# A change to a kernel

A Trainium2 kernel in raw Bass. Each change is traced through the code before it is run; then its result is given, and at the end why.

## The inputs

From the reference program:

~~~python
kernel_name = 'mk_xattn_ffn_d1_seqx_r4_f78b94'
~~~

The reference program's inputs, by name, type and shape:

~~~text
x: float32 [4, 512, 256]
ctx_1024: float32 [4, 1024, 256]
mask_BxS2_ik0: int32 [4, 1024]
L0_xattn_w_q: float32 [256, 256]
L0_xattn_w_k: float32 [256, 256]
L0_xattn_w_v: float32 [256, 256]
L0_xattn_w_o: float32 [256, 256]
L0_ffn_ln1_weight: float32 [256]
L0_ffn_ln1_bias: float32 [256]
L0_ffn_ln2_weight: float32 [256]
L0_ffn_ln2_bias: float32 [256]
L0_ffn_qkv_weight: float32 [384, 256]
L0_ffn_proj_weight: float32 [256, 256]
L0_ffn_router_weight: float32 [8, 256]
L0_ffn_moe_w1: float32 [8, 256, 512]
L0_ffn_moe_w2: float32 [8, 512, 256]
~~~

## The kernel

This version passes the check below. Parts that the changes do not touch are left out, as marked.

~~~python
import numpy as np
import concourse.bass as bass
from concourse import mybir
from contextlib import ExitStack
F32 = mybir.dt.float32
F32R = mybir.dt.float32r
BF16 = mybir.dt.bfloat16
I32 = mybir.dt.int32
ALU = mybir.AluOpType
ACT = mybir.ActivationFunctionType
AX = mybir.AxisListType
P = 128
B, SQ, SK, D = 4, 512, 1024, 256
H, DK = 16, 16
KC = D // P
QT, KT = SQ // P, SK // P
NT = B * QT
EPS = 1e-5
MASKED = -10000.0
PAIRS = 4
UNITS = 2 * B
QUADS = 2 * UNITS
GROUPS = QUADS * KT
R_MASK = 3 * DK
R_MAX = R_MASK + 1
R_ALL = R_MAX + 2
HALF = 64
LEAD = 3
GROUP_STEPS = (("score", 0), ("jobs", slice(0, 1)), ("score", 1), ("score", 2), ("weigh", 0), ("jobs", slice(1, 2)),
               ("score", 3), ("jobs", slice(2, None)))
def attention_order():
    def maxes(quad):
        return [("max", quad, hp, qt, kh) for hp in range(2) for qt in range(QT) for kh in range(2)] + [("nm", quad), ("mxt", quad)]
    before = [("rate", 0), ("xn", 0), ("w", "q"), ("c", 0, 1), ("w", "k"), ("xT", 0), ("k", 0, 1, 0), ("k", 0, 1, 1), ("rope", 0, 1), ("c", 0, 0),
              ("q", 0, 0), ("q", 0, 1), ("rope", 0, 2), ("k", 0, 0, 0), ("k", 0, 0, 1), ("rope", 0, 0), ("w", "v"), ("w", "o"), ("rate", 1)]
    before += [("v", 0, g, n) for g in range(2) for n in range(2)] + maxes(0)
    timed = []
    for quad in range(1, QUADS):
        first, last = max(8 * (quad - 1) - LEAD, 0), 8 * quad - LEAD
        todo = maxes(quad)
        timed += [(first + (last - first) * n / len(todo), j) for n, j in enumerate(todo)]
    for t in range(1, B):
        g = 32 * (t - 1)
        c = g if t == 1 else g - 6
        timed += [(c, ("c", t, 0)), (c + 4, ("c", t, 1)), (g + 1, ("k", t, 0, 0)), (g + 2, ("k", t, 0, 1)), (g + 2, ("rope", t, 0)),
                  (g + 6, ("k", t, 1, 0)), (g + 7, ("k", t, 1, 1)), (g + 7, ("rope", t, 1)),
                  (g + 5.5, ("xn", t)), (g + 8, ("xT", t)), (g + 10.5, ("q", t, 0)), (g + 11.5, ("q", t, 1)), (g + 11.5, ("rope", t, 2))]
        timed += [(g + 18 + 2 * n, ("v", t, n // 2, n % 2)) for n in range(4)]
    for quad in range(QUADS - 1):
        timed.append((8 * quad + 9.3, ("out", quad)))
    for b in range(B - 1):
        g = 32 * b + 32
        timed += [(g + 2.5, ("oT", b)), (g + 3.4, ("oP", b, 0)), (g + 4.2, ("oP", b, 1))]
    timed.sort(key=lambda x: x[0])
    places = [[j for t, j in timed if int(t) == g] for g in range(GROUPS)]
    after = [("out", QUADS - 1), ("oT", B - 1), ("oP", B - 1, 0), ("oP", B - 1, 1)]
    order = before + [j for now in places for j in now] + after
    index = {j: n for n, j in enumerate(order)}
    assert len(index) == len(timed) + len(before) + len(after)
    for b in range(1, B):
        assert index[("xT", b)] < index[("out", 4 * (b - 1))]
        assert b < 2 or index[("oT", b - 2)] < index[("xn", b)] and index[("oP", b - 2, 1)] < index[("xT", b)]
        assert index[("q", b, 1)] < index.get(("oT", b - 1), len(order))
        assert all(index[("v", b - 1, g, 1)] < index[("c", b, g)] for g in range(2))
    return order, index, before, places, after
def cross_attention(nc, ctx, io, xt, wide, narrow, values):
    order, index, before, places, after = attention_order()
    def sb(name, shape, dt=F32):
        return ctx.enter_context(nc.sbuf_tensor(name, shape, dt))
    def sem(name):
        return ctx.enter_context(nc.semaphore(name))
    ident = sb("ident", [P, P])
    w_hi = {w: sb(f"w{w}_hi", [P, KC, D], F32R) for w in "qkvo"}
    w_lo = {w: sb(f"w{w}_lo", [P, KC, D], F32R) for w in "qkvo"}
    tab = sb("tab", [P, 2, 2, 512])
    mask_i = sb("mask_i", [B * KT, P], I32)
    mask_s = sb("mask_s", [B * KT, P])
    keep = [sb(f"keep{i}", [P, 512]) for i in range(2)]
    stats = sb("stats", [P, NT, 6])
    mv = sb("mv", [P, NT, 2])
    varc = sb("varc", [P, NT])
    std = sb("std", [P, NT])
    rstd = sb("rstd", [P, NT])
    xT_hi = sb("xT_hi", [P, KC, SQ], F32R)
    xT_lo = sb("xT_lo", [P, KC, SQ], F32R)
    craw = sb("craw", [P, KC, 512])
    c_hi = [sb(f"c_hi{i}", [P, KC, 512], F32R) for i in range(2)]
    c_lo = [sb(f"c_lo{i}", [P, KC, 512], F32R) for i in range(2)]
    turn_a = [sb(f"turn_a{i}", [P, 2, 512]) for i in range(2)]
    turn_b = [sb(f"turn_b{i}", [P, 2, 512]) for i in range(2)]
    qst = [sb(f"qst{i}", [P, PAIRS, SQ], F32R) for i in range(3)]
    kst = [sb(f"kst{i}", [P, PAIRS, SK], F32R) for i in range(3)]
    mx = [sb(f"mx{i}", [P, QT, 2, 2, 2]) for i in range(2)]
    nm = sb("nm", [P, QT, 2, 2])
    mh = [sb(f"mh{i}", [P, QT, 2, 2, 2], F32R) for i in range(2)]
    mxp = sb("mxp", [8, SQ])
    vaug = [sb(f"vaug{i}", [P, KT, H, DK + 1]) for i in range(2)]
    NP = 8
    probs = sb("probs", [P, NP, SQ])
    wraw = {w: probs[:, n, :].rearrange("p (k d) -> p k d", k=KC) for n, w in enumerate("qkvo")}
    turn_a.append(probs[:, 4:6, :])
    turn_b.append(probs[:, 6:8, :])
    outT = sb("outT", [P, SQ])
    ones = outT[0:2, :]
    rec = sb("rec", [P, 16])
# ... lines 106 to 108 left out
    q_dram = nc.dram_tensor("q_pieces", [B, 3, 2, P, SQ], F32, kind="Internal").ap()
    k_dram = nc.dram_tensor("k_pieces", [B, R_MAX, H, SK], F32, kind="Internal").ap()
# ... lines 111 to 123 left out
    dve_step, pool_step = sem("dve_step"), sem("pool_step")
    pe_done, dve_done, act_done, pool_done = sem("pe_done"), sem("dve_done"), sem("act_done"), sem("pool_done")
    score_ready, exp_done, pv_done, outT_set = sem("score_ready"), sem("exp_done"), sem("pv_done"), sem("outT_set")
    BY_DVE = {("rope", 0, 2), ("rope", 0, 0)}
    def turned_by_dve(j):
        return ("rope", j[1], 2 if j[0] == "q" else j[2]) in BY_DVE
    def on_pe(j):
        return j[0] in ("xT", "q", "k", "v", "max", "mxt", "out", "oT", "oP")
    def on_act(j):
        return j[0] in ("w", "xT", "v", "mxt", "oT") or (j[0] in ("q", "k") and not turned_by_dve(j))
    def lo_by_pool(j):
        return j[0] == "c" and j[1] > 0 or j in (("w", "v"), ("w", "o"))
    def on_dve(j):
        return j[0] in ("xn", "xT", "max", "nm", "out", "oT", "oP") or j in (("c", 0, 0), ("c", 0, 1)) or j in BY_DVE or (j[0] in ("q", "k") and turned_by_dve(j)) or (j[0] == "w" and not lo_by_pool(j))
    def on_pool(j):
        return lo_by_pool(j) or (j[0] == "rope" and j not in BY_DVE)
    def counted(mine):
        n, out = 0, {}
        for j in order:
            if mine(j):
                n += 1
                out[j] = n
        return out
    pe_no, act_no, dve_no, pool_no = counted(on_pe), counted(on_act), counted(on_dve), counted(on_pool)
    def in_ring(j):
        return j[0] in ("q", "k", "v", "mxt", "score")
    ring = [j for j in before if in_ring(j)]
    for g in range(GROUPS):
        for what, n in GROUP_STEPS:
            ring += [("score", 4 * g + n)] if what == "score" else [j for j in places[g][n] if in_ring(j)] if what == "jobs" else []
    ring_no = {j: n for n, j in enumerate(ring)}
    wide_no = counted(lambda j: on_pe(j) and not in_ring(j))
    wide_jobs = list(wide_no)
    def by_pe(j):
        return pe_done, pe_no[j]
    def by_act(j):
        return act_done, act_no[j]
    def by_dve(j):
        return dve_done, dve_no[j]
    def by_pool(j):
        return pool_done, pool_no[j]
    def by_splitter(j):
        return by_pool(j) if lo_by_pool(j) else by_dve(j)
    def by_turner(j):
        return by_dve(j) if j in BY_DVE else by_pool(j)
    def slot_of(j):
        return narrow[ring_no[j] % 3][:, :] if in_ring(j) else wide[wide_no[j] % 2]
    def emptied(j):
        if j[0] == "score":
            return exp_done, j[1] + 1
        return by_act(j) if in_ring(j) and not (j[0] in ("q", "k") and turned_by_dve(j)) else by_dve(j)
    def slot_emptied(j):
        if in_ring(j):
            return emptied(ring[ring_no[j] - 3]) if ring_no[j] >= 3 else None
        return emptied(wide_jobs[wide_no[j] - 3]) if wide_no[j] >= 3 else None
    def last_before(j, kinds):
        return next((i for i in reversed(order[:index[j]]) if i[0] in kinds), None)
    blocks = [j for j in order if j[0] == "rope"]
    in_sets = [j for j in blocks if j != ("rope", 0, 2)]
    def set_of(b, part):
        return 2 if (b, part) == (0, 2) else in_sets.index(("rope", b, part)) % 2
    def sets_stored(j):
        i = set_of(*j[1:])
        return turned_out[i], 48 * (1 if i == 2 else in_sets.index(j) // 2 + 1)
    def set_before(j):
        return in_sets[in_sets.index(j) - 2] if j in in_sets[2:] else None
    c_blocks = [(j[1], j[2]) for j in order if j[0] == "c" and j[1:] != (0, 0)]
    k_blocks = [j for j in blocks if j[2] < 2]
    def kept(j):
        n = k_blocks.index(j)
        return keep_in[n % 2], 16 * (n // 2 + 1)
    block = ctx.enter_context(nc.Block())
    @block.sync
    def _(sp):
        def load_x(b):
            sp.dma_start(xt[:, QT * b:QT * b + QT, :],
                         io["x"][SQ * b:SQ * b + SQ, :].rearrange("(t p) d -> p t d", p=P)).then_inc(x_in[b], 16)
        def load_context(b, g):
            n = c_blocks.index((b, g))
            if n > 0:
                sp.wait_ge(*by_splitter(("c", *c_blocks[n - 1])))
            sp.dma_start(craw[:, :, :], io["ctxT"][:, SK * b + 512 * g:SK * b + 512 * g + 512].rearrange("(k p) t -> p k t", p=P)).then_inc(c_in, 16)
        def load_keep(b, g):
            n = k_blocks.index(("rope", b, g))
            if n >= 2:
                sp.wait_ge(*by_turner(k_blocks[n - 2]))
            sp.dma_start(keep[n % 2][:, :].bitcast(I32), io["mask"].rearrange("(b k) p -> b (k p)", b=B)[b:b + 1, 512 * g:512 * g + 512].to_broadcast([P, 512])).then_inc(keep_in[n % 2], 16)
        def store_turned(b, part):
            sp.wait_ge(*by_turner(("rope", b, part)))
            i = set_of(b, part)
            for n, src in enumerate((turn_a, turn_a, turn_b) if part == 2 else (turn_a, turn_b, turn_a)):
                if part == 2:
                    dst = q_dram[b, n].rearrange("e p t -> p e t")
                else:
                    dst = k_dram[b, DK * n:DK * n + DK, :, 512 * part:512 * part + 512].rearrange("(e d) h t -> (d h) e t", e=2)
                sp.dma_start(dst, src[i][:, :, :]).then_inc(turned_out[i], 16)
        def stored(b, part):
            sp.wait_ge(*sets_stored(("rope", b, part)))
        def load_stack(u):
# ... lines 223 to 226 left out
            k = k_dram[b].rearrange("r (c i h) t -> c i r h t", c=2, i=2)[c]
            for heads in ((slice(0, 2), slice(2, PAIRS)) if u == 0 else (slice(0, PAIRS),)):
                landed = quad_in if u == 0 and heads.start == 0 else stack_in[u % 3]
                stored(b, 2)
                for i in range(2):
                    sp.dma_start(qst[u % 3][HALF * i:HALF * i + R_MASK, heads, :].bitcast(F32), q[i][:, heads, :]).then_inc(landed, 16)
                stored(b, 0)
                stored(b, 1)
                if c == 0:
                    sp.wait_ge(shut_out[b], 16)
                for i in range(2):
                    sp.dma_start(kst[u % 3][HALF * i:HALF * i + R_MAX, heads, :].bitcast(F32), k[i][:, heads, :]).then_inc(landed, 16)
        def load_table(half):
            sp.dma_start(tab[:, half, :, :], io["tab"][:, half]).then_inc(tab_in[half], 16)
        def load_max_rows(quad):
            u, h = quad // 2, 2 * (quad % 2)
            sp.wait_ge(*by_act(("mxt", quad)))
            for i in range(2):
                r = HALF * i
                sp.dma_start(qst[u % 3][r + R_MAX:r + R_ALL, h:h + 2, :].rearrange("a h t -> a (h t)").bitcast(F32),
                             mxp[4 * i:4 * i + 4, :]).then_inc(maxrow_in[quad % 2], 16)
# ... lines 248 to 314 left out
    def lower(engine, lo, raw, hi):
        return engine.tensor_tensor(lo[:, :, :], raw[:, :, :], hi[:, :, :].bitcast(F32), ALU.subtract)
    @block.gpsimd
    def _(pool):
        steps = [0]
        def step(ins):
            steps[0] += 1
            ins.then_inc(pool_step, 1)
        def settle():
            pool.wait_ge(pool_step, steps[0])
        nc.gpsimd.memset(ones, 1.0).then_inc(ones_set, 1)
        pool.wait_ge(ones_set, 1)
        for i in range(3):
            for r in (0, HALF):
                pool.dma_start(qst[i][r + R_MASK:r + R_MAX, :, :].bitcast(F32),
                               ones[0:1, :].unsqueeze(1).to_broadcast([1, PAIRS, 512])).then_inc(ones_in, 16)
                pool.dma_start(kst[i][r + R_MAX:r + R_ALL, :, :].rearrange("r h (a n) -> r (h a) n", n=512).bitcast(F32),
                               ones.unsqueeze(1).to_broadcast([2, 2 * PAIRS, 512])).then_inc(ones_in, 16)
        for i in range(2):
            nc.gpsimd.memset(vaug[i][:, :, :, DK:DK + 1], 1.0).then_inc(values_prepared, 1)
        for j in order:
            if not on_pool(j):
                continue
            if j[0] == "c":
                b, g = j[1:]
                pool.wait_ge(c_in, 16 * (c_blocks.index((b, g)) + 1))
                pool.wait_ge(*by_pe(("v", b - 1, g, 1)))
                step(nc.gpsimd.tensor_copy(c_hi[g][:, :, :], craw[:, :, :]))
                settle()
                lower(nc.gpsimd, c_lo[j[2]], craw, c_hi[j[2]]).then_inc(pool_done, 1)
            elif j[0] == "w":
                pool.wait_ge(*by_act(j))
                lower(nc.gpsimd, w_lo[j[1]], wraw[j[1]], w_hi[j[1]]).then_inc(pool_done, 1)
            else:
                b, part = j[1:]
                pool.wait_ge(*by_act(("q", b, 1) if part == 2 else ("k", b, part, 1)))
                pool.wait_ge(tab_in[part % 2], 16)
                if part < 2:
                    pool.wait_ge(*kept(j))
                turn(nc.gpsimd, step, settle, b, part).then_inc(pool_done, 1)
    @block.scalar
    def _(act):
        def load_weight(w):
            act.dma_start(wraw[w], io["w" + w].rearrange("(k p) n -> p k n", p=P)).then_inc(w_in[w], 16)
# ... lines 359 to 361 left out
        for w in "vo":
            load_weight(w)
        def job(j):
            kind = j[0]
            if kind == "rate":
                tiles = slice(0, QT) if j[1] == 0 else slice(QT, NT)
                act.wait_ge(var_set, j[1] + 1)
                nc.scalar.activation(std[:, tiles], varc[:, tiles], ACT.Sqrt).then_inc(std_set, 1)
            if not on_act(j):
                return
            if kind == "w":
                act.wait_ge(w_in[j[1]], 16)
                nc.scalar.activation(w_hi[j[1]][:, :, :], wraw[j[1]], ACT.Copy).then_inc(act_done, 1)
                return
            act.wait_ge(*by_pe(j))
            slot = slot_of(j)
            if kind in ("xT", "oT"):
                before_it = last_before(j, ("q", "oP"))
                if before_it is not None:
                    act.wait_ge(*by_pe(before_it))
                dst, src = xT_hi[:, :, :], slot[:, :, :]
            elif kind in ("q", "k"):
                b, part, eo = (j[1], 2, j[2]) if kind == "q" else j[1:]
                block_of = ("rope", b, part)
                if set_before(block_of):
                    act.wait_ge(*sets_stored(set_before(block_of)))
                dst, src = turn_a[set_of(b, part)][:, eo, :], slot
            elif kind == "v":
                b, g, n = j[1:]
                if b < 2:
                    act.wait_ge(values_prepared, 3)
                else:
                    act.wait_ge(pv_done, 32 * (b - 1))
                kt = 4 * g + 2 * n
                dst, src = vaug[b % 2][:, kt:kt + 2, :, 0:DK], slot.rearrange("p (k h d) -> p k h d", k=2, h=H)
            else:
                quad = j[1]
                if quad > 0:
                    act.wait_ge(maxrow_in[(quad - 1) % 2], 32 * ((quad - 1) // 2 + 1))
                dst, src = mxp[:, :], slot[0:8, :]
            nc.scalar.activation(dst, src, ACT.Copy).then_inc(act_done, 1)
        def exponential(g, hq):
            n = 4 * g + hq
            act.wait_ge(score_ready, n + 1)
            if n >= NP:
                act.wait_ge(pv_done, (n - NP) // 4 + 1)
            nc.scalar.activation(probs[:, n % NP, :], narrow[ring_no["score", n] % 3][:, :], ACT.Exp, scale=DK ** -0.5).then_inc(exp_done, 1)
        def take_out(quad):
            act.wait_ge(pv_done, 8 * (quad + 1))
            if quad >= 1:
                act.wait_ge(*by_pe(("out", quad - 1)))
            nc.scalar.activation(outT[:, :], values[:, :], ACT.Copy).then_inc(outT_set, 1)
        for j in before:
            job(j)
        act.wait_ge(ones_in, 12 * 16)
        act.wait_ge(*sets_stored(("rope", 0, 2)))
        for w in ("v", "o"):
            act.wait_ge(*by_pool(("w", w)))
        for g in range(GROUPS):
            for what, n in GROUP_STEPS:
                if what == "score":
                    exponential(g, n)
                elif what == "weigh" and g % 8 == 0 and g > 0:
                    take_out(g // 8 - 1)
                elif what == "jobs":
                    for j in places[g][n]:
                        job(j)
        take_out(QUADS - 1)
        for j in after:
            job(j)
    @block.vector
    def _(dve):
        steps = [0]
        def step(ins):
            steps[0] += 1
            ins.then_inc(dve_step, 1)
        def settle():
            dve.wait_ge(dve_step, steps[0])
        def statistics(i, batches):
            for b in batches:
                dve.wait_ge(x_in[b], 16)
                for t in range(QT * b, QT * b + QT):
                    step(nc.vector.bn_stats(stats[:, t, :], xt[:, t, :]))
            settle()
            tiles = slice(QT * batches[0], QT * batches[-1] + QT)
            for t in range(tiles.start, tiles.stop):
                step(nc.vector.bn_aggr(mv[:, t, :], stats[:, t, :]))
# ... lines 449 to 453 left out
        def masks():
            dve.wait_ge(mask_in, 16)
            nc.vector.tensor_scalar(mask_s[:, :], mask_i[:, :], 0.0, MASKED * DK ** 0.5, ALU.is_equal, ALU.mult).then_inc(mask_set, 1)
        nc.vector.memset(values[:, :], 0.0).then_inc(values_prepared, 1)
        for j in order:
# ... lines 459 to 466 left out
            if on_pe(j):
                dve.wait_ge(*by_pe(j))
                slot = slot_of(j)
            if kind == "xn":
                b = j[1]
                if b == 1:
                    dve.wait_ge(*by_pe(("xT", 0)))
                elif b > 1:
                    dve.wait_ge(*by_pe(("oT", b - 2)))
                for t in range(QT):
                    last = nc.vector.tensor_scalar(xn[:, t, :], xt[:, QT * b + t, :], mv[:, QT * b + t, 0:1],
# ... lines 478 to 481 left out
            elif kind == "c":
# ... lines 483 to 490 left out
                last = lower(nc.vector, c_lo[g], raw, c_hi[g])
            elif kind in ("xT", "oT"):
                dve.wait_ge(*by_act(j))
                last = nc.vector.tensor_tensor(xT_lo[:, :, :], slot[:, :, :], xT_hi[:, :, :].bitcast(F32), ALU.subtract)
            elif kind == "rope":
                b, part = j[1:]
# ... lines 497 to 499 left out
            elif kind == "k":
                b, g, eo = j[1:]
                dve.wait_ge(*kept(("rope", b, g)))
                if eo == 0:
                    n_keep = k_blocks.index(("rope", b, g)) % 2
                    step(nc.vector.tensor_scalar(keep[n_keep][:, :], keep[n_keep][:, :].bitcast(I32), 0.0, None, ALU.not_equal))
                    settle()
                last = nc.vector.tensor_tensor(turn_a[set_of(b, g)][:, eo, :], slot, keep[n_keep][:, :], ALU.mult)
            elif kind == "q":
                b, eo = j[1:]
                n = set_of(b, 2)
                dve.wait_ge(tab_in[0], 16)
                step(nc.vector.tensor_tensor(turn_b[n][:, eo, :], slot, tab[:, 0, 0, :], ALU.mult))
                last = nc.vector.tensor_tensor(turn_a[n][:, eo, :], slot, tab[:, 0, 1, :], ALU.mult)
            elif kind == "max":
                quad, hp, qt, kh = j[1:]
                last = nc.vector.tensor_reduce(mx[quad % 2][:, qt, :, hp, kh], slot[:, :, :], axis=AX.X, op=ALU.max)
            elif kind == "nm":
                quad = j[1]
                dve.wait_ge(*by_dve(("max", quad, 1, QT - 1, 1)))
                step(nc.vector.tensor_reduce(nm[:, :, :, :], mx[quad % 2][:, :, :, :, :], axis=AX.X, op=ALU.max, negate=True))
                settle()
                if quad >= 2:
                    dve.wait_ge(*by_pe(("mxt", quad - 2)))
                step(nc.vector.tensor_copy(mh[quad % 2][:, :, :, 0, :], nm[:, :, :, :]))
                settle()
                last = nc.vector.tensor_tensor(mh[quad % 2][:, :, :, 1, :], nm[:, :, :, :], mh[quad % 2][:, :, :, 0, :].bitcast(F32), ALU.subtract)
            elif kind == "out":
                b, first = j[1] // 4, 64 * (j[1] % 4)
                if b > 0 and first == 0:
                    dve.wait_ge(*by_pe(("oT", b - 1)))
                if first == 0 and b + 1 < B:
                    dve.wait_ge(*by_pe(("xT", b + 1)))
                if j[1] > 0:
                    dve.wait_ge(*by_dve(("out", j[1] - 1)))
                o = slot[:, 0, :].rearrange("p (q h e) -> p q h e", q=QT, e=32)
                step(nc.vector.reciprocal(rec[:, :].rearrange("p (q h e) -> p q h e", q=QT, e=1), o[:, :, :, DK:DK + 1]))
                settle()
                last = nc.vector.tensor_tensor(attn[:, :, first:first + 64].rearrange("p q (h d) -> p q h d", d=DK), o[:, :, :, 0:DK],
                                               rec[:, :].rearrange("p (q h e) -> p q h e", q=QT, e=1).to_broadcast([P, QT, 4, DK]),
                                               ALU.mult)
            elif kind == "oP":
                b, n = j[1:]
                xb = xt[:, QT * b + 2 * n:QT * b + 2 * n + 2, :]
                last = nc.vector.tensor_tensor(xb, slot[:, 0, :].rearrange("p (t d) -> p t d", d=D), xb, ALU.add)
            last.then_inc(dve_done, 1)
    @block.tensor
    def _(pe):
        pe.wait_ge(ident_in, 16)
        def product(out, left, right):
            for i, (a, c) in enumerate(((0, 0), (0, 1), (1, 0))):
                for k in range(KC):
                    last = nc.tensor.matmul(out, left(a, k), right(c, k), start=(i, k) == (0, 0), stop=(i, k) == (2, KC - 1))
            return last
        def weight(w, cols=slice(0, D)):
            return lambda a, k: (w_hi, w_lo)[a][w][:, k, cols]
        def transposed(cols):
            return lambda a, k: (xT_hi, xT_lo)[a][:, k, cols]
        def context(g, cols):
            return lambda a, k: (c_hi, c_lo)[a][g][:, k, cols]
        def job(j):
            if not on_pe(j):
                return
            kind = j[0]
            slot = slot_of(j)
            if slot_emptied(j):
                pe.wait_ge(*slot_emptied(j))
            if kind == "xT":
                pe.wait_ge(*by_dve(("xn", j[1])))
                for k in range(KC):
                    for t in range(QT):
                        last = nc.tensor.transpose(slot[:, k, P * t:P * t + P], xn[:, t, P * k:P * k + P], ident[:, :])
            elif kind == "q":
                if j[2] == 0:
                    pe.wait_ge(*by_dve(("xT", j[1])))
                    pe.wait_ge(*by_splitter(("w", "q")))
                last = product(slot, weight("q", slice(P * j[2], P * j[2] + P)), transposed(slice(0, SQ)))
            elif kind == "k":
                b, g, eo = j[1:]
                if eo == 0:
                    pe.wait_ge(*by_splitter(("c", b, g)))
                    pe.wait_ge(*by_splitter(("w", "k")))
                last = product(slot, weight("k", slice(P * eo, P * eo + P)), context(g, slice(0, 512)))
            elif kind == "v":
                b, g, n = j[1:]
                if (b, g, n) == (0, 0, 0):
                    pe.wait_ge(*by_splitter(("w", "v")))
                for i in range(2):
                    last = product(slot[:, D * i:D * i + D], context(g, slice(P * (2 * n + i), P * (2 * n + i) + P)), weight("v"))
            elif kind == "max":
                quad, hp, qt, kh = j[1:]
                u, h = quad // 2, 2 * (quad % 2) + hp
                if (quad, hp, qt, kh) == (0, 0, 0, 0):
                    pe.wait_ge(quad_in, 64)
                if (hp, qt, kh) == (0, 0, 0) and (quad % 2 == 0 and quad > 0 or quad == 1):
                    pe.wait_ge(stack_in[u % 3], 64 * (u // 3 + 1))
                for i in (1, 0):
                    r = HALF * i
                    last = nc.tensor.matmul(slot[:, i, :], qst[u % 3][r:r + R_MAX, h, P * qt:P * qt + P],
                                            kst[u % 3][r:r + R_MAX, h, 512 * kh:512 * kh + 512], start=True, stop=True)
            elif kind == "mxt":
                pe.wait_ge(*by_dve(("nm", j[1])))
                for qt in range(QT):
                    last = nc.tensor.transpose(slot[0:8, P * qt:P * qt + P],
                                               mh[j[1] % 2][:, qt, :, :, :].rearrange("p i l h -> p (i l h)").bitcast(F32), ident[:, :])
            elif kind == "out":
                pe.wait_ge(outT_set, j[1] + 1)
                for qt in range(QT):
                    last = nc.tensor.transpose(slot[:, 0, P * qt:P * qt + P], outT[:, P * qt:P * qt + P], ident[:, :])
            elif kind == "oT":
                pe.wait_ge(*by_dve(("out", 4 * j[1] + 3)))
                for k in range(KC):
                    for t in range(QT):
                        last = nc.tensor.transpose(slot[:, k, P * t:P * t + P], attn[:, t, P * k:P * k + P], ident[:, :])
            elif kind == "oP":
                b, n = j[1:]
                pe.wait_ge(*by_dve(("oT", b)))
                pe.wait_ge(*by_splitter(("w", "o")))
                for i in range(2):
                    t = 2 * n + i
                    last = product(slot[:, 0, D * i:D * i + D], transposed(slice(P * t, P * t + P)), weight("o"))
            last.then_inc(pe_done, 1)
        def score(g, hq):
            u, quad, kt = g // 16, g // 8, g % 8
            n, h, r = 4 * g + hq, 2 * (quad % 2) + hq // 2, HALF * (hq % 2)
            if kt == 0 and hq == 0:
                pe.wait_ge(maxrow_in[quad % 2], 32 * (quad // 2 + 1))
            if slot_emptied(("score", n)):
                pe.wait_ge(*slot_emptied(("score", n)))
            nc.tensor.matmul(narrow[ring_no["score", n] % 3][:, :], kst[u % 3][r:r + R_ALL, h, P * kt:P * kt + P],
                             qst[u % 3][r:r + R_ALL, h, :], start=True, stop=True).then_inc(score_ready, 1)
        def weigh(g):
            b, kt = g // 32, g % 8
            pe.wait_ge(exp_done, 4 * g + 4)
            if g == 0:
                pe.wait_ge(values_prepared, 3)
            if g % 32 == 0:
                pe.wait_ge(*by_act(("v", b, 1, 1)))
            if kt == 0 and g > 0:
                pe.wait_ge(outT_set, g // 8)
            for hq in range(4):
                h = 4 * (g // 8 % 4) + hq
                last = nc.tensor.matmul(values[32 * hq:32 * hq + DK + 1, :], vaug[b % 2][:, kt, h, :], probs[:, (4 * g + hq) % NP, :],
                                        start=kt == 0, stop=kt == KT - 1)
            last.then_inc(pv_done, 1)
        for j in before:
            job(j)
        for g in range(GROUPS):
            for what, n in GROUP_STEPS:
                if what == "score":
                    score(g, n)
                elif what == "weigh" and g >= 1:
                    weigh(g - 1)
                elif what == "jobs":
                    for j in places[g][n]:
                        job(j)
        weigh(GROUPS - 1)
        for j in after:
            job(j)
E_, F, EH = 8, 512, 4
FC = F // P
REP = H // EH
QKV = D + 2 * EH * DK
LEAST = -3.4028234663852886e38
RING = 4
PRODUCT_TIME = {"up": 1.3, "down": 2.6}
def latency(item):
    return {"stats": 2, "root": 1, "first": 1.3, "keep": 1.3, "moments": 3., "again": 1., "rates": 1., "norm": 1.27, "turn": 1, "qkv": 0.5, "score": 0.9 * (item[-1] + 1), "exps": 5, "shares": 3,
            "mix": 0.96 * (item[-1] + 1), "out": 0.8, "router": 2.8, "gates": 2}[item[0]]
def second_block_order():
    def merge(a, b):
        out, ta, tb, a, b = [], 0.0, 0.0, list(a), list(b)
        while a or b:
            if b and (not a or tb <= ta):
                tb += latency(b[0])
                out.append(b.pop(0))
# ... lines 676 to 678 left out
        return out
    def begin(j):
        return [("first", j)]
    def keep(j):
        return [("keep", j)]
    def moments(g):
        return [("moments", g), ("root", g, 0), ("again", g), ("root", g, 1), ("rates", g)]
    def turns(j, r):
        return [("turn", j, r, 0), ("turn", j, r, 1)]
    def scores(j):
        return [x for s in range(B) for x in (("qkv", j, s), ("score", j, s))]
    def attend(j):
        return [("exps", j), ("shares", j)] + [("mix", j, s) for s in range(B)]
    def project(j):
        return turns(j, 1) + [("out", j, s) for s in range(B)]
    def end(j):
        return [("stats", j, 2), ("root", j, 2), ("norm", j, 2)] + turns(j, 2) + [("router", j), ("gates", j)]
    beside = [scores(1) + attend(1)[:3] + keep(1) + attend(1)[3:] + merge(project(1), begin(2)) + merge(turns(2, 0) + scores(2), end(1)),
              attend(2)[:3] + keep(2) + attend(2)[3:] + merge(project(2), begin(3)) + merge(turns(3, 0) + scores(3), end(2)),
              attend(3)[:3] + keep(3) + attend(3)[3:] + project(3) + end(3), []]
    def up(u):
        return [("up", *u, f) for f in range(FC)]
    def down(u):
        items = [("down", *u, pair) for pair in range(2)]
        if u[1] == QT - 1 and u[0] + RING < E_:
            items += [("expert", u[0] + RING, 0), ("expert", u[0] + RING, 1)]
        return items
    order = []
    for item in moments(0) + begin(0) + turns(0, 0) + merge(scores(0), moments(1)) + attend(0)[:3] + begin(1) + attend(0)[3:4] + keep(0) + attend(0)[4:] + project(0) + turns(1, 0) + end(0):
        order.append(item)
        if item == ("first", 0):
            order += [("weights", 0), ("weights", 1)]
        for e, behind in enumerate((("score", 0, B - 1), ("mix", 0, B - 1), ("out", 0, B - 1))):
            if item == behind:
                order += [("expert", e, 0), ("expert", e, 1)]
    units = [(e, c) for c in range(QT) for e in range(RING)] + [(e, c) for e in range(RING, E_) for c in range(QT)]
    order += up(units[0])
    for c in range(QT):
# ... lines 717 to 725 left out
        else:
            between += up(units[n + 1]) + down(units[n])
        todo = beside[c]
        at, whole = 0.0, sum(latency(i) for i in todo)
        spent, length = 0.0, sum(PRODUCT_TIME.get(i[0], 0) for i in between)
        for item in between:
            order.append(item)
            spent += PRODUCT_TIME.get(item[0], 0)
            while todo and at / whole < spent / length:
                at += latency(todo[0])
                order.append(todo.pop(0))
        order += todo
        if c < QT - 1:
            order += up(units[n + 1])
    for n in range(RING * QT, len(units)):
        if n + 1 < len(units):
            order += up(units[n + 1])
        order += down(units[n])
    return order, units
def second_block(nc, ctx, io, xt, wide, narrow, values, out):
    order, units = second_block_order()
    index = {item: n for n, item in enumerate(order)}
    def sb(name, shape, dt=F32):
        return ctx.enter_context(nc.sbuf_tensor(name, shape, dt))
    def sem(name):
        return ctx.enter_context(nc.semaphore(name))
# ... lines 752 to 794 left out
    pe_done, act_done, dve_done, pool_done = sem("pe_done2"), sem("act_done2"), sem("dve_done2"), sem("pool_done2")
# ... lines 796 to 798 left out
    ON_PE = ("turn", "qkv", "out", "router", "up", "down")
    ON_ACT = ("weights", "expert", "root", "turn", "qkv", "exps", "router", "up")
    ON_DVE = ("weights", "moments", "again", "rates", "stats", "first", "keep", "norm", "turn", "score", "exps", "shares", "mix", "out", "router", "gates", "up", "down")
    ON_POOL = ("expert", "score", "mix", "out")
    def alone(item):
        return item[0] in ("score", "mix") and item[2] == B - 1
    def count(kinds, item):
        assert item[0] in kinds and item in index, item
        return sum(i[0] in kinds and not (kinds is ON_POOL and alone(i)) for i in order[:index[item] + 1])
    def by_pe(item):
        return pe_done, count(ON_PE, item)
    def by_act(item):
        return act_done, count(ON_ACT, item)
    def by_dve(item):
        return dve_done, count(ON_DVE, item)
    def by_pool(item):
        return pool_done, count(ON_POOL, item)
    def bank(item):
        return 0 if item[0] == "router" else item[-1] % 2
    on_path = [i for i in order if i[0] in ("turn", "qkv", "out", "router")]
    def last_read(item):
        before = [i for i in on_path[:on_path.index(item)] if bank(i) == bank(item)]
        if not before:
            return None
        return by_act(before[-1]) if before[-1][0] == "qkv" or (before[-1][0] == "turn" and before[-1][2] != 1) else by_dve(before[-1])
    def full_read(item):
        n = index[item]
        before = [i for i in order[:n] if i[0] == "turn" and i[2] != 1 and i[3] == item[3]]
        if not before:
            return None
        return by_dve(before[-1]) if before[-1][2] == 0 else by_pe(("router", before[-1][1]))
    def norm_read(item):
        before = [i for i in order[:index[item]] if i[0] in ("first", "norm")]
        return by_pe(("turn", before[-1][1], 0 if before[-1][0] == "first" else 2, 1)) if before else None
# ... lines 833 to 835 left out
    def _(sp):
        sp.dma_start(ident[:, :], io["ident"]).then_inc(const_in, 16)
        sp.dma_start(lncol[:, :, :], io["lncol"]).then_inc(const_in, 16)
        sp.dma_start(iota[:, :], io["iota"]).then_inc(const_in, 16)
        sp.dma_start(weights[0][0], io["wqkv"].rearrange("(k p) n -> p k n", p=P)).then_inc(raw_in[0], 16)
        sp.dma_start(weights[1][0], io["wproj"].rearrange("(k p) n -> p k n", p=P)).then_inc(raw_in[1], 16)
        sp.dma_start(router[:, :, :], io["router"].rearrange("(k p) n -> p k n", p=P)).then_inc(router_in, 16)
        for e in range(E_):
            for i, name in enumerate(("w1", "w2")):
                sp.wait_ge(*(by_dve(("weights", i)) if e == 0 else by_pool(("expert", e - 1, i))))
                sp.dma_start(raw[i][:, :, :], io[name][e].rearrange("(k p) n -> p k n", p=P)).then_inc(raw_in[i], 16)
        rows = out.rearrange("(s t p) d -> t p s d", s=B, p=P)
        for c in range(QT):
            sp.wait_ge(*by_dve(("down", E_ - 1, c, 1)))
            sp.dma_start(rows[c], xv[:, :, c, :]).then_inc(stored, 16)
        sp.wait_ge(stored, 16 * QT)
    def shared(j, s, a):
        return qkv[:, s, a:a + EH * DK].rearrange("p (g r d) -> p g r d", g=EH, r=1).to_broadcast([P, EH, REP, DK])
    def by_group(a):
        return a.rearrange("p (g r d) -> p g r d", g=EH, r=REP)
    def group(g):
        return slice(0, 1) if g == 0 else slice(1, QT)
    def multiply(engine, item, buf):
        kind, j, s = item
        for t in range(s + 1):
            if kind == "score":
                last = engine.tensor_tensor(by_group(buf[:, t, :]), by_group(qkv[:, s, 0:D]), shared(j, t, D), ALU.mult)
            else:
                weight = share[:, s, t, :].rearrange("p (g r d) -> p g r d", g=EH, d=1).to_broadcast([P, EH, REP, DK])
                last = engine.tensor_tensor(by_group(buf[:, t, :]), weight, shared(j, t, D + EH * DK), ALU.mult)
        return last
    @block.gpsimd
    def _(pool):
        def expert(e, i):
            hi, lo = (w1_hi, w1_lo) if i == 0 else (w2_hi, w2_lo)
            pool.wait_ge(*by_act(("expert", e, i)))
            nc.gpsimd.tensor_tensor(lo[e % RING][:, :, :], raw[i][:, :, :], hi[e % RING][:, :, :].bitcast(F32), ALU.subtract).then_inc(pool_done, 1)
        def buffer(item):
            n = products.index(item)
            if n >= 2:
                pool.wait_ge(*by_dve(products[n - 2]))
            return prod[n % 2]
        for item in order:
            kind = item[0]
            if kind == "expert":
                expert(*item[1:])
            elif kind in ("score", "mix") and not alone(item):
                j, s = item[1:]
                buf = buffer(item)
                pool.wait_ge(*(by_act(("qkv", j, s)) if kind == "score" else by_dve(("shares", j))))
                last = multiply(nc.gpsimd, item, buf)
                if kind == "mix" and s < B - 1:
                    last = nc.gpsimd.memset(sc[:, s, s + 1:B, :], LEAST)
                last.then_inc(pool_done, 1)
            elif kind == "out":
                j, s = item[1:]
                pool.wait_ge(*by_dve(item))
                nc.gpsimd.tensor_tensor(xv[:, s, j, :], xv[:, s, j, :], hs[j % 2][:, s, :], ALU.add).then_inc(pool_done, 1)
    @block.scalar
    def _(act):
        steps = 0
        for item in order:
# ... lines 898 to 945 left out
            elif kind == "up":
# ... lines 947 to 951 left out
                if n >= 2:
                    act.wait_ge(*by_pe(("down", *units[n - 2], 1)))
                act.wait_ge(act_step, steps)
                nc.scalar.activation(hid_hi[n % 2][:, f, :], up_banks[f], ACT.Copy).then_inc(act_done, 1)
    @block.vector
    def _(dve):
        steps = [0]
        def step(ins):
            steps[0] += 1
            ins.then_inc(dve_step, 1)
        def settle():
            dve.wait_ge(dve_step, steps[0])
        def variances(tile):
            for s in range(B):
                step(nc.vector.bn_stats(stats[:, s, :], tile(s)))
            settle()
            for s in range(B):
                step(nc.vector.bn_aggr(mv[:, s, :], stats[:, s, :]))
            settle()
            return nc.vector.tensor_scalar_add(varc[:, :], mv[:, :, 1], EPS)
        def normalise(dst, tile):
            step(nc.vector.reciprocal(rstd[:, :], std[:, :]))
            settle()
            for s in range(B):
                last = nc.vector.tensor_scalar(dst[:, s, :], tile(s), mv[:, s, 0:1], rstd[:, s:s + 1], ALU.subtract, ALU.mult)
            return last
# ... lines 978 to 1101 left out
                def per_tile(a):
                    return a.unsqueeze(2).to_broadcast([P, B, E_])
# ... lines 1104 to 1144 left out
    def _(pe):
        pe.wait_ge(const_in, 48)
        def product(dst, hi, lo, cols, w_hi, w_lo):
            chunks = hi.shape[1]
            for i, (a, w) in enumerate(((hi, w_hi), (hi, w_lo), (lo, w_hi))):
                for k in range(chunks):
                    last = nc.tensor.matmul(dst, a[:, k, cols], w[:, k, :], start=(i, k) == (0, 0), stop=(i, k) == (2, chunks - 1))
            return last
        for item in order:
# ... lines 1154 to 1158 left out
            if kind == "turn":
                j, r, k = item[1:]
                pe.wait_ge(*by_dve((("first", j), ("mix", j, B - 1), ("norm", j, 2))[r]))
                src = ao if r == 1 else norm
                for s in range(B):
# ... lines 1164 to 1203 left out
            else:
                continue
            last.then_inc(pe_done, 1)
def tables():
    inv = 1.0 / np.float32(10000.0) ** (np.arange(0, DK, 2, dtype=np.float32) / DK)
    ang = np.arange(SK, dtype=np.float32)[:, None] * inv.astype(np.float32)[None, :]
    c, s = (np.repeat(v.T, P // (DK // 2), axis=0) for v in (np.cos(ang), np.sin(ang)))
    turn = np.stack([c, s], axis=1).reshape(P, 2, 2, 512).transpose(0, 2, 1, 3)
    return {"tab": np.ascontiguousarray(turn), "ident": np.eye(P, dtype=np.float32),
            "iota": np.tile(np.arange(E_, dtype=np.float32), (P, 1))}
def program(nc, io, out):
    with ExitStack() as ctx:
        xt = ctx.enter_context(nc.sbuf_tensor("xt", [P, NT, D], F32))
        wide = [ctx.enter_context(nc.psum_tensor(f"wide{i}", [P, 2, 512], F32)) for i in range(2)]
        narrow = [ctx.enter_context(nc.psum_tensor(f"narrow{i}", [P, 512], F32)) for i in range(3)]
        values = ctx.enter_context(nc.psum_tensor("values", [P, 512], F32))
        with ExitStack() as part:
            cross_attention(nc, part, io, xt, wide, narrow, values)
        with ExitStack() as part:
            second_block(nc, part, io, xt, wide, narrow, values, out)
def kernel(**inputs):
# ... lines 1225 to 1227 left out
    T = np.ascontiguousarray
# ... lines 1229 to 1244 left out
    io = {n: nc.dram_tensor("in_" + n, v.shape, mybir.dt.from_np(v.dtype), kind="ExternalInput").ap() for n, v in arrays.items()}
    out = nc.dram_tensor("out", (B * SQ, D), F32, kind="ExternalOutput").ap()
# ... lines 1247 to 1250 left out
~~~

## The check

Each version is built for the chip and then run in the instruction-level simulator with its race detector on. The run must end, and the outputs must be finite and agree with the reference within bounds. A version can fail by a data race, a semaphore race, a deadlock, NaN or inf, wrong values, a read of memory that it has not written, or a refusal by the build. The simulator fills memory that was never written with NaN and refuses most reads of bytes that still belong to an earlier tile. The race detector takes semaphore waits and drains, with what follows from them, as order. Queue order serves between TensorE's matmuls and transposes, except in the row-tile case below; on another engine it does not order a compute instruction's write after an earlier compute instruction's read, whatever the distance. It also counts as data races, when nothing orders them, two engines on one PSUM bank and 32-partition quadrant, reads included; two matmuls from different row tiles of one tiling mode into one bank and quadrant; and two Pool instructions in which different Q7 cores both read or both write the same 16 partitions, the cores being counted from each operand's start partition. A wait on an engine's compute instruction covers its earlier compute instructions. Most reads of SBUF or PSUM bytes last written under another tensor's name are refused, padding included.

## Change 1, to the kernel above

~~~diff
--- before.py
+++ after.py
@@ -26,8 +26,6 @@
 R_ALL = R_MAX + 2
 HALF = 64
 LEAD = 3
-GROUP_STEPS = (("score", 0), ("jobs", slice(0, 1)), ("score", 1), ("score", 2), ("weigh", 0), ("jobs", slice(1, 2)),
-               ("score", 3), ("jobs", slice(2, None)))
 def attention_order():
     def maxes(quad):
         return [("max", quad, hp, qt, kh) for hp in range(2) for qt in range(QT) for kh in range(2)] + [("nm", quad), ("mxt", quad)]
@@ -38,7 +36,7 @@
     for quad in range(1, QUADS):
         first, last = max(8 * (quad - 1) - LEAD, 0), 8 * quad - LEAD
         todo = maxes(quad)
-        timed += [(first + (last - first) * n / len(todo), j) for n, j in enumerate(todo)]
+        timed += [(first + (last - first) * n / (len(todo) - 1), j) for n, j in enumerate(todo[:-1])] + [(last + 0.6, todo[-1])]
     for t in range(1, B):
         g = 32 * (t - 1)
         c = g if t == 1 else g - 6
@@ -52,9 +50,20 @@
         g = 32 * b + 32
         timed += [(g + 2.5, ("oT", b)), (g + 3.4, ("oP", b, 0)), (g + 4.2, ("oP", b, 1))]
     timed.sort(key=lambda x: x[0])
-    places = [[j for t, j in timed if int(t) == g] for g in range(GROUPS)]
+    def steps_of(g):
+        here = [j for t, j in timed if int(t) == g]
+        tops, rest = [[j for j in here if (j[0] == "max") == is_max] for is_max in (True, False)]
+        first, later = rest[:1], rest[1:]
+        halved = first and first[0][0] in ("q", "k", "v", "oP")
+        steps = [("score", 4 * g)] + [("begin" if halved else "job", j) for j in first] + [("score", 4 * g + 1)]
+        steps += [("finish", j) for j in first if halved] + [("score", 4 * g + 2)] + [("job", j) for j in tops[:1]]
+        steps += [("weigh", g - 1)] * (g > 0) + [("score", 4 * g + 3)]
+        for n in range(max(len(tops) - 1, len(later))):
+            steps += [("job", j) for j in tops[1 + n:2 + n] + later[n:n + 1]]
+        return steps
+    steps = [steps_of(g) for g in range(GROUPS)]
     after = [("out", QUADS - 1), ("oT", B - 1), ("oP", B - 1, 0), ("oP", B - 1, 1)]
-    order = before + [j for now in places for j in now] + after
+    order = before + [j for now in steps for what, j in now if what in ("job", "finish")] + after
     index = {j: n for n, j in enumerate(order)}
     assert len(index) == len(timed) + len(before) + len(after)
     for b in range(1, B):
@@ -62,9 +71,9 @@
         assert b < 2 or index[("oT", b - 2)] < index[("xn", b)] and index[("oP", b - 2, 1)] < index[("xT", b)]
         assert index[("q", b, 1)] < index.get(("oT", b - 1), len(order))
         assert all(index[("v", b - 1, g, 1)] < index[("c", b, g)] for g in range(2))
-    return order, index, before, places, after
+    return order, index, before, steps, after
 def cross_attention(nc, ctx, io, xt, wide, narrow, values):
-    order, index, before, places, after = attention_order()
+    order, index, before, group_steps, after = attention_order()
     def sb(name, shape, dt=F32):
         return ctx.enter_context(nc.sbuf_tensor(name, shape, dt))
     def sem(name):
@@ -148,9 +157,8 @@
     def in_ring(j):
         return j[0] in ("q", "k", "v", "mxt", "score")
     ring = [j for j in before if in_ring(j)]
-    for g in range(GROUPS):
-        for what, n in GROUP_STEPS:
-            ring += [("score", 4 * g + n)] if what == "score" else [j for j in places[g][n] if in_ring(j)] if what == "jobs" else []
+    for now in group_steps:
+        ring += [("score", j) if what == "score" else j for what, j in now if what == "score" or what in ("begin", "job") and in_ring(j)]
     ring_no = {j: n for n, j in enumerate(ring)}
     wide_no = counted(lambda j: on_pe(j) and not in_ring(j))
     wide_jobs = list(wide_no)
@@ -400,8 +408,7 @@
                     act.wait_ge(maxrow_in[(quad - 1) % 2], 32 * ((quad - 1) // 2 + 1))
                 dst, src = mxp[:, :], slot[0:8, :]
             nc.scalar.activation(dst, src, ACT.Copy).then_inc(act_done, 1)
-        def exponential(g, hq):
-            n = 4 * g + hq
+        def exponential(n):
             act.wait_ge(score_ready, n + 1)
             if n >= NP:
                 act.wait_ge(pv_done, (n - NP) // 4 + 1)
@@ -417,15 +424,14 @@
         act.wait_ge(*sets_stored(("rope", 0, 2)))
         for w in ("v", "o"):
             act.wait_ge(*by_pool(("w", w)))
-        for g in range(GROUPS):
-            for what, n in GROUP_STEPS:
+        for now in group_steps:
+            for what, j in now:
                 if what == "score":
-                    exponential(g, n)
-                elif what == "weigh" and g % 8 == 0 and g > 0:
-                    take_out(g // 8 - 1)
-                elif what == "jobs":
-                    for j in places[g][n]:
-                        job(j)
+                    exponential(j)
+                elif what == "weigh" and j % 8 == 7:
+                    take_out(j // 8)
+                elif what in ("job", "finish"):
+                    job(j)
         take_out(QUADS - 1)
         for j in after:
             job(j)
@@ -546,10 +552,11 @@
     @block.tensor
     def _(pe):
         pe.wait_ge(ident_in, 16)
-        def product(out, left, right):
-            for i, (a, c) in enumerate(((0, 0), (0, 1), (1, 0))):
-                for k in range(KC):
-                    last = nc.tensor.matmul(out, left(a, k), right(c, k), start=(i, k) == (0, 0), stop=(i, k) == (2, KC - 1))
+        def product(out, left, right, part=None):
+            passes = [(a, c, k) for a, c in ((0, 0), (0, 1), (1, 0)) for k in range(KC)]
+            for n, (a, c, k) in enumerate(passes):
+                if part is None or n // KC in part:
+                    last = nc.tensor.matmul(out, left(a, k), right(c, k), start=n == 0, stop=n == len(passes) - 1)
             return last
         def weight(w, cols=slice(0, D)):
             return lambda a, k: (w_hi, w_lo)[a][w][:, k, cols]
@@ -557,6 +564,47 @@
             return lambda a, k: (xT_hi, xT_lo)[a][:, k, cols]
         def context(g, cols):
             return lambda a, k: (c_hi, c_lo)[a][g][:, k, cols]
+        def project_inputs(j):
+            kind = j[0]
+            if kind == "q" and j[2] == 0:
+                pe.wait_ge(*by_dve(("xT", j[1])))
+                pe.wait_ge(*by_splitter(("w", "q")))
+            elif kind == "k" and j[3] == 0:
+                pe.wait_ge(*by_splitter(("c", j[1], j[2])))
+                pe.wait_ge(*by_splitter(("w", "k")))
+            elif kind == "v" and j[1:] == (0, 0, 0):
+                pe.wait_ge(*by_splitter(("w", "v")))
+            elif kind == "oP":
+                pe.wait_ge(*by_dve(("oT", j[1])))
+                pe.wait_ge(*by_splitter(("w", "o")))
+        def project(j, halves):
+            kind, slot = j[0], slot_of(j)
+            if kind == "q":
+                passes = [(0, 1), (2,)]
+                for i in halves:
+                    last = product(slot, weight("q", slice(P * j[2], P * j[2] + P)), transposed(slice(0, SQ)), passes[i])
+            elif kind == "k":
+                b, g, eo = j[1:]
+                passes = [(0, 1), (2,)]
+                for i in halves:
+                    last = product(slot, weight("k", slice(P * eo, P * eo + P)), context(g, slice(0, 512)), passes[i])
+            elif kind == "v":
+                b, g, n = j[1:]
+                for i in halves:
+                    last = product(slot[:, D * i:D * i + D], context(g, slice(P * (2 * n + i), P * (2 * n + i) + P)), weight("v"))
+            else:
+                b, n = j[1:]
+                for i in halves:
+                    t = 2 * n + i
+                    last = product(slot[:, 0, D * i:D * i + D], transposed(slice(P * t, P * t + P)), weight("o"))
+            return last
+        def begin(j):
+            if slot_emptied(j):
+                pe.wait_ge(*slot_emptied(j))
+            project_inputs(j)
+            project(j, (0,))
+        def finish(j):
+            project(j, (1,)).then_inc(pe_done, 1)
         def job(j):
             if not on_pe(j):
                 return
@@ -569,23 +617,9 @@
                 for k in range(KC):
                     for t in range(QT):
                         last = nc.tensor.transpose(slot[:, k, P * t:P * t + P], xn[:, t, P * k:P * k + P], ident[:, :])
-            elif kind == "q":
-                if j[2] == 0:
-                    pe.wait_ge(*by_dve(("xT", j[1])))
-                    pe.wait_ge(*by_splitter(("w", "q")))
-                last = product(slot, weight("q", slice(P * j[2], P * j[2] + P)), transposed(slice(0, SQ)))
-            elif kind == "k":
-                b, g, eo = j[1:]
-                if eo == 0:
-                    pe.wait_ge(*by_splitter(("c", b, g)))
-                    pe.wait_ge(*by_splitter(("w", "k")))
-                last = product(slot, weight("k", slice(P * eo, P * eo + P)), context(g, slice(0, 512)))
-            elif kind == "v":
-                b, g, n = j[1:]
-                if (b, g, n) == (0, 0, 0):
-                    pe.wait_ge(*by_splitter(("w", "v")))
-                for i in range(2):
-                    last = product(slot[:, D * i:D * i + D], context(g, slice(P * (2 * n + i), P * (2 * n + i) + P)), weight("v"))
+            elif kind in ("q", "k", "v", "oP"):
+                project_inputs(j)
+                last = project(j, (0, 1))
             elif kind == "max":
                 quad, hp, qt, kh = j[1:]
                 u, h = quad // 2, 2 * (quad % 2) + hp
@@ -611,17 +645,11 @@
                 for k in range(KC):
                     for t in range(QT):
                         last = nc.tensor.transpose(slot[:, k, P * t:P * t + P], attn[:, t, P * k:P * k + P], ident[:, :])
-            elif kind == "oP":
-                b, n = j[1:]
-                pe.wait_ge(*by_dve(("oT", b)))
-                pe.wait_ge(*by_splitter(("w", "o")))
-                for i in range(2):
-                    t = 2 * n + i
-                    last = product(slot[:, 0, D * i:D * i + D], transposed(slice(P * t, P * t + P)), weight("o"))
             last.then_inc(pe_done, 1)
-        def score(g, hq):
+        def score(n):
+            g, hq = divmod(n, 4)
             u, quad, kt = g // 16, g // 8, g % 8
-            n, h, r = 4 * g + hq, 2 * (quad % 2) + hq // 2, HALF * (hq % 2)
+            h, r = 2 * (quad % 2) + hq // 2, HALF * (hq % 2)
             if kt == 0 and hq == 0:
                 pe.wait_ge(maxrow_in[quad % 2], 32 * (quad // 2 + 1))
             if slot_emptied(("score", n)):
@@ -644,15 +672,18 @@
             last.then_inc(pv_done, 1)
         for j in before:
             job(j)
-        for g in range(GROUPS):
-            for what, n in GROUP_STEPS:
+        for now in group_steps:
+            for what, j in now:
                 if what == "score":
-                    score(g, n)
-                elif what == "weigh" and g >= 1:
-                    weigh(g - 1)
-                elif what == "jobs":
-                    for j in places[g][n]:
-                        job(j)
+                    score(j)
+                elif what == "weigh":
+                    weigh(j)
+                elif what == "begin":
+                    begin(j)
+                elif what == "finish":
+                    finish(j)
+                else:
+                    job(j)
         weigh(GROUPS - 1)
         for j in after:
             job(j)
~~~

### Trace

1. The hunks in order.
- `GROUP_STEPS` goes, so the fixed split of each group's jobs goes.
- `timed += ...` for quads 1 and up: the max/nm jobs are spread over `len(todo) - 1`, and the mxt job moves to `last + 0.6`.
- `places` becomes `steps_of(g)`: "max" jobs form `tops`, all others form `rest`. `order` is rebuilt from "job" and "finish" entries. The returned value is now `steps`.
- `ring` is built from `group_steps`, with "begin" and "job" taking `narrow` slots.
- `exponential(n)` and the scalar loop: take_out on `j % 8 == 7`, jobs on "job"/"finish".
- `product` gains `part`. New `project_inputs`, `project`, `begin` and `finish` touch `narrow`, `wide` and `pe_done`.
- The q/k/v/oP branches merge in `job`, and `score(n)` uses `divmod`.
- The PE loop dispatches the five kinds of step.

2. `product` with `part`. `passes` has 3 x KC = 6 entries, n = 0..5. For q and k, `passes = [(0, 1), (2,)]`: half 0 gives n//2 in {0, 1}, so n = 0..3, with start at n = 0. Half 1 gives n = 4, 5, with stop at n = 5. With `halves = (0, 1)` all six are issued in the former order (hi·hi, hi·lo, lo·hi). For v and oP each half is a complete product on its own 256 columns of the bank. The second start comes after the first half's sum is complete, so clearing the bank's bits costs nothing; the Trainium skill's PSUM page says a start clears bits and not data. Values hold.

3. The ring. In a group with a halved job the ring reads s(4g), j, s(4g+1), s(4g+2), s(4g+3). Could the score between the halves land in j's bank? Consecutive ring numbers k+1 and k+2 differ mod 3, so no. Could a score wait on an unfinished j? The ring entry three after j is s(4g+3), and `("finish", j)` stands before s(4g+2) on PE and on ACT. For oP, the number comes from `wide_no`, built over `order`, and no wide job falls between begin and finish. Closed.

4. Increments on `pe_done`. `begin` makes none, and `finish` attaches one to its last matmul. `order` lists j at its finish, so `pe_no` counts match the increments. The PE page says matmuls complete in program order, so that increment covers the first half too.

5. ACT's take_out. At g = 8 the step is ("weigh", 7), 7 % 8 == 7, so take_out(0) waits `pv_done` >= 8, which weigh(7) supplies at the same place on PE. weigh(7) waits `exp_done` >= 32, from exponentials of group 7. weigh(8) in group 9 waits `outT_set` >= 1. No cycle. The last take_out(15) is unchanged.

6. Exponentials: exp(4g) waits `pv_done` >= g - 1, that is weigh(g-2), issued in group g-1. Holds for g = 2 (needs 1) and g = 127 (needs 126).

7. The order asserts. xT(1) in group 8 precedes out(0) at 9.3. oT(0) at 34.5 precedes xn(2) at 37.5. oP(0,1) at 36.2 precedes xT(2) at 40. q(b,1) at +11.5 precedes oT(b-1) at +34.5. v(1,1,1) at 24 precedes c(2,·) at 26 and 30. All pass, and each job still appears once. No assert compares nm with its maxes.

8. Times of max, nm and mxt. `maxes(quad)` has 2 x QT x 2 = 16 max jobs, then nm, then mxt: `len(todo)` = 18, divisor 17. max number 15 is ("max", quad, 1, 3, 1) and nm is number 16.
- Quad 1: first = max(0 - 3, 0) = 0, last = 5. max 14 is at 4.12, max 15 at 4.41, nm at 4.71, mxt at 5.6.
- Quad 2: first = 5, last = 13. max 14 is at 11.59, max 15 at 5 + 120/17 = 12.06, nm at 5 + 128/17 = 12.53, mxt at 13.6.
- Last quad, 15: first = 109, last = 117. max 15 at 116.06, nm at 116.53.
So max 15 and nm of one quad always fall into one group.

9. Does steps_of keep max 15 before nm in that group? Group 4 (quad 1): `rest` is [("c", 1, 1) at 4, nm(1)] and `tops` is [max 14, max 15]. `first` = c(1,1), then `tops[:1]` = max 14, then in the trailing loop n = 0 yields max 15 followed by nm(1). The order holds for quad 1.

10. Group 12 (quad 2). Other jobs with int(t) == 12: for t = 1 the list has c 0, 4; k 1, 2, 6, 7; ropes 2, 7, 11.5; xn 5.5; xT 8; q 10.5, 11.5; v 18 to 24. For t = 2 it starts at 26. The out jobs are at 9.3 and 17.3, oT(0) at 34.5, mxt(1) at 5.6. None is in group 12. Hence `tops` = [("max", 2, 1, 3, 1)] and `rest` = [("nm", 2)].
`first, later = rest[:1], rest[1:]` makes `first` = [nm(2)]; "nm" is not in the halved kinds. The steps are score 48, job nm(2), score 49, score 50, job max(2,1,3,1), weigh 11, score 51. So nm(2) stands before max 15 in `order`.

11. What DVE does there. `for j in order:` reaches nm(2) first. Its branch starts with `dve.wait_ge(*by_dve(("max", quad, 1, QT - 1, 1)))`, and `by_dve` gives `dve_done, dve_no[j]`. `on_dve` holds for "nm" and "max", so if nm(2) is number N, max(2,1,3,1) is N + 1. Only N - 1 increments of `dve_done` can have happened. The N + 1st comes from DVE's own later reduce. All `dve_done` increments come through `last.then_inc(dve_done, 1)` in this same loop, in this order. The wait cannot be met.

12. Could omitted lines 459-466 at the loop head rescue it? They precede the printed nm branch, which carries the wait as shown, and every job's increment follows its own branch; the printed lines suffice. The rest stalls in turn: PE issues max(2,1,3,1) and later wide jobs, then waits for wide slots that DVE must empty, or for mxt(2)'s `by_dve(("nm", 2))` in group 13.

13. Is anything met earlier? In group 1 the k begin waits on `by_splitter(("c", 1, 0))`, a Pool job from group 0 that waits for v(0,0,1) from `before`. In group 2 k(1,0,1) precedes rope(1,0), as the stable sort keeps list order. In group 5 `rest` is xn(1), mxt(1), after nm(1). Group 8 scores wait `maxrow_in[1]`, fed from mxt(1) in group 5. In group 11 q(1,1) precedes rope(1,2). No race or bad read shows up before group 12. kernel, load_stack, merge, second_block_order, statistics and turn are partly left out and do not bear on this.

14. Weighing. The split product, ring, ACT reordering and counts hold on the printed lines. The one fault is certain on every schedule: from quad 2 the nm job is hoisted as `rest[:1]` ahead of the last max job, and DVE waits for its own later increment. The forecast is a deadlock in the Vector stream at ("nm", 2).

Verdict before the run: it deadlocks (chance of passing: 3 in 100).

### Result

The version deadlocked.

~~~text
DeadlockException: Deadlock detected!
simulate(): machine quiescent with 41 timeline(s) still parked — deadlock:
  core 0 I-127: parked on SemWait { wait: SyncWait { sync_type: semaphore, id: 139, ant_name: Some("act_done"), wait_mode: sem_ge_imm, wait_value: Some(21), wait_reg: None }, receive_overhead_ns: 0 }
  core 0 I-2472: parked on SemWait { wait: SyncWait { sync_type: semaphore, id: 138, ant_name: Some("dve_done"), wait_mode: sem_ge_imm, wait_value: Some(66), wait_reg: None }, receive_overhead_ns: 7 }
  core 0 I-358: parked on SemWait { wait: SyncWait { sync_type: semaphore, id: 112, ant_name: Some("c_in"), wait_mode: sem_ge_imm, wait_value: Some(64), wait_reg: None }, receive_overhead_ns: 8 }
  core 0 I-3616: parked on SemWait { wait: SyncWait { sync_type: semaphore, id: 138, ant_name: Some("dve_done"), wait_mode: sem_ge_imm, wait_value: Some(65), wait_reg: None }, receive_overhead_ns: 29 }
[cut]
~~~

## Trying a fix

Steps 10 and 11 found it. In the cut message, I-2472 waits for `dve_done` 66, the count of ("max", 2, 1, 3, 1), at nm(2), number 65; I-3616 waits for 65 at mxt(2). `rest[:1]` must leave nm to the trailing loop, for every quad.

~~~diff
--- before.py
+++ after.py
@@ -54,5 +54,6 @@
         here = [j for t, j in timed if int(t) == g]
         tops, rest = [[j for j in here if (j[0] == "max") == is_max] for is_max in (True, False)]
-        first, later = rest[:1], rest[1:]
+        cut = 0 if rest and rest[0][0] == "nm" else 1
+        first, later = rest[:cut], rest[cut:]
         halved = first and first[0][0] in ("q", "k", "v", "oP")
         steps = [("score", 4 * g)] + [("begin" if halved else "job", j) for j in first] + [("score", 4 * g + 1)]
~~~

For quads 2 and up, each nm group holds only max number 15 in `tops`, issued before weigh, so nm in `later` always follows it; quad 1 keeps its good order. All engines derive counts and ring slots from the same steps, so these stay consistent. The remaining risk is a fault after group 12, or in the left-out Sync order, that the deadlock hid. A pass is likely. Chance of passing: 90 in 100.

The patched version passed the check.

The run ends without the deadlock, so both waits are met; it does not test nm's new place alone, and the patched version was not run on a chip. The patch cures the fault and keeps the halved products. In groups where nm came first, it gives up only nm's early place after score 4g. "`rest[:1]` must leave nm to the trailing loop" asks too much: nm need only follow its last max. No other printed place needs mending.

## Why change 1 failed

The rule comes from the code: the nm branch waits for its quad's last "max" through `by_dve`, and only a later instruction of the same stream would raise `dve_done` that far, so the max has to stand earlier in `order`. In the first kernel the `GROUP_STEPS` slices kept time order. A chip would hang too, since the Trainium skill's hang-debugging page names unsatisfiable semaphore waits as a cause.

The trace in hindsight. Steps 8 to 11 decided it. The N and N + 1 of step 11 are 65 and 66 by recount, and the message shows both values.

Step 12 is false in "PE issues max(2,1,3,1) and later wide jobs". In group 13 `rest` holds only mxt(2), so after score 52 it is PE's first job, ahead of the three quad 3 maxes, and it stops PE on `dve_done` 65. PE issues no wide job after max(2,1,3,1) before it stops. Step 14's "from quad 2 the nm job is hoisted" is too wide if it is read as every later quad: in group 20 v(1,0,1) at 20 takes the place of `first`, so the last max of quad 3 stays ahead of nm(3).

Step 12 also touched left-out lines at the head of the Vector loop; the reported wait for 66 settles that they do not rescue it. The patched version passed, so the deadlock hid no second fault that the check finds.

To carry over. When a change regroups or hoists jobs in a generated order, recount each job's place and check that every wait on the same engine's own counter names a job placed earlier. Look at every group, and above all at those where the dependent job comes first in the list from which one job is hoisted.
